# A change to a kernel

A Trainium2 kernel in raw Bass. Each change is traced through the code before it is run; then its result is given, and at the end why.

## The inputs

From the reference program:

~~~python
kernel_name = 'mk_seq_postln_d2_jaxref_r8_61a16f'
~~~

The reference program's inputs, by name, type and shape:

~~~text
L0_attn_hidden_states: float32 [4, 1024, 128]
L0_attn_Wq: float32 [128, 128]
L0_attn_Wk: float32 [128, 128]
L0_attn_Wv: float32 [128, 128]
L0_attn_conv_q: float32 [128, 4]
L0_attn_conv_k: float32 [128, 4]
L0_attn_conv_v: float32 [128, 4]
L0_attn_Wb: float32 [4, 128]
L0_attn_Wmix: float32 [4, 128]
L0_attn_norm_w: float32 [32]
L0_attn_Wo: float32 [128, 128]
L0_ffn_router_w: float32 [8, 128]
L0_ffn_w1: float32 [8, 256, 128]
L0_ffn_w2: float32 [8, 128, 256]
L1_attn_a_param: float32 [128]
L1_attn_w_in: float32 [8, 16, 16]
L1_attn_w_a: float32 [8, 16, 16]
L1_ffn_w1_w: float32 [512, 128]
L1_ffn_w1_s: float32 [512]
L1_ffn_w2_w: float32 [512, 128]
L1_ffn_w2_s: float32 [512]
L1_ffn_h1_w: float32 [512, 512]
L1_ffn_h1_s: float32 [512]
L1_ffn_h2_w: float32 [512, 512]
L1_ffn_h2_s: float32 [512]
L1_ffn_w3_w: float32 [128, 512]
L1_ffn_w3_s: float32 [128]
~~~

## The kernel

This version passes the check below. Parts that the changes do not touch are left out, as marked.

~~~python
from contextlib import ExitStack
import numpy as np
import concourse.bass as bass
import concourse.mybir as mybir
from concourse.alu_op_type import AluOpType as ALU
F32 = mybir.dt.float32
F32R = mybir.dt.float32r
U32 = mybir.dt.uint32
ACT = mybir.ActivationFunctionType
AX = mybir.AxisListType
B, L, D = 4, 1024, 128
NH, DK, C = 4, 32, 32
TOK = 128
NT = L // TOK
W = B * TOK
CN = TOK // C
CT = B * CN
NC = NT * CT
TAPS = 4
HALO = TAPS - 1
E, HID = 8, 256
HC = HID // 128
FF = 512
FC = FF // 128
# ... lines 25 to 29 left out
NPACK = 6
C_ID, C_MEAN, C_HEAD, C_CAUSAL, C_EYE, C_SEL = 0, 128, 256, 384, 416, 448
N_CONST = C_SEL + E
V_S1, V_S2, V_HS1, V_HS2, V_S3, V_NORM, V_AP = 0, 4, 8, 12, 16, 17, 18
V_EPS, V_L2E, N_VEC = 19, 20, 21
def build(nc, io):
    ctx = ExitStack()
    with ctx:
# ... lines 38 to 53 left out
        cst = sb("cst", [128, N_CONST])
        vec = sb("vec", [128, N_VEC])
# ... lines 56 to 60 left out
        sel = sb("sel", [40, E], F32R)
        wsm = sb("wsm", [128, 5, 128])
# ... lines 63 to 67 left out
        hst = sb("hst", [128, B])
        spv = sb("spv", [128, 12])
        gtT = sb("gtT", [64, W], F32R)
# ... lines 71 to 78 left out
        m1, m2, m3, m4 = (sb(n, [128, W]) for n in ("m1", "m2", "m3", "m4"))
# ... lines 80 to 84 left out
        tb = sb("tb", [128, B, CN, C])
        at_texp = top[0]
        texp = sb("texp", [128, 2, B, NH, C])
        spread = sb("spread", [128, 8, NH, C])
        sexp = sb("sexp", [128, B, NH, DK])
# ... lines 90 to 94 left out
        fbh = sb("fbh", [128, FC, W], F32R); fbl = sb("fbl", [128, FC, W], F32R)
# ... lines 96 to 99 left out
        wqkv = over("wqkv", [128, 3, 128], F32, temps)
        conv = over("conv", [128, 3, TAPS, 128], F32, temps + 2048)
        tmpv = over("tmpv", [128, 768], F32, temps)
        tmpg = over("tmpg", [128, 256], F32, temps + 4096)
        wtap = over("wtap", [128, 3, TAPS, 128], F32, at_wm)
        wtaph = over("wtaph", [128, 3, TAPS, 128], F32R, at_fa)
        wtapl = over("wtapl", [128, 3, TAPS, 128], F32R, at_fa + 6144)
        stg = over("stg", [128, WM], F32, at_x)
        kkc = over("kkc", [128, NC, C], F32, at_fb)
        ttc = over("ttc", [128, NC, C], F32, at_fa)
# ... lines 110 to 122 left out
        O_G, O_U, O_H1, O_H2, O_W3 = 0, FF, 2 * FF, 2 * FF + FC * FF, 2 * FF + 2 * FC * FF
# ... lines 124 to 136 left out
        S = {n: sem(n) for n in names}
# ... lines 138 to 146 left out
        CREDIT.update(qn_done=2, kq_done=3, gram_read=3, gram_done=3, ss_done=3, v_done=2, pk_stored=17, qkv_proj=4,
                      qkv_act=3)
# ... lines 149 to 151 left out
        V, A, P, G = nc.vector, nc.scalar, nc.tensor, nc.gpsimd
        def rep(ap, axis, n):
            shape = list(ap.shape)
            shape[axis] = n
            return ap.broadcast_to(shape)
        def heads(n):
            return rep(cst[:, C_HEAD:C_HEAD + 128].rearrange("p (o h c) -> p o h c", o=1, h=NH), 1, n)
        def f32(ap):
            return ap.bitcast(F32)
# ... lines 161 to 190 left out
        def _(sp):
            def load_x(t):
                sp.dma_start(xt[:, :, :], io["xh"][:, bass.ds(t * B, B), :]).then_inc(S["x_in"], 16)
            def load_tb(t):
                sp.dma_start(tb[:, :, :, :].rearrange("p b n c -> p (b n) c"),
                             io["tt"][:, bass.ds(t * CT, CT), :]).then_inc(S["tb_in"], 16)
            def load_tile(t):
                sp.wait_ge(*after("y1", t))
                load_x(t)
                sp.wait_ge(*after("o_ready", t))
                sp.dma_start(pk[:, :, 1:, :], io["pack"][:, bass.ds(t * CT, CT), :, :]).then_inc(S["pk_loaded"], 16)
                load_tb(t)
# ... lines 203 to 216 stand in the diff
            def next_x(t):
                sp.wait_ge(*after("qkv_proj", 3 * (t - 1) + 1))
                load_x(t)
            def stage1(t, s):
                if not isinstance(t, int) or t + 1 < NT:
                    load_ws(t + 1)
                if not isinstance(t, int) or t + 2 < NT:
                    next_x(t + 2)
                sp.wait_ge(*after("gram_read", 2 * t + 2))
                sp.wait_ge(*after("pk_stored", 16 * t))
                sp.dma_start(io["pack"][:, bass.ds(t * CT, CT), :, :], pks[s][:, :, 1:, :]).then_inc(S["pk_stored"], 16)
            load_ws(0)
            next_x(1)
            tiles_of_stage1(sp, stage1)
            sp.wait_ge(*after("kq_done", 2 * NT))
            sp.dma_start(stg[:, :], io["wm"]).then_inc(S["wm_in"], 16)
            sp.wait_ge(*after("qkv_proj", 3 * NT))
            load_x(0)
            sp.wait_ge(*after("pk_stored", 16 * NT))
            sp.dma_start(pk[:, :, 1:, :], io["pack"][:, 0:CT, :, :]).then_inc(S["pk_loaded"], 16)
# ... lines 237 to 243 stand in the diff
                if a is not None and (not isinstance(a, int) or a < NT - 1):
                    load_tile(a + 1)
                if l is not None:
                    store_out(l)
            schedule(sp, dense, tails)
            sp.wait_ge(*after("out_stored", 16 * NT))
        @block.tensor
        def _(pe):
            def mm(out, lhsT, rhs, start=True, stop=True, skip=False):
                return P.matmul(out, lhsT, rhs, start=start, stop=stop, skip_group_check=skip)
            def mm3(out, wh, wl, xh, xl, start=True, stop=True):
                mm(out, wh, xl, start=start, stop=False)
                mm(out, wl, xh, start=False, stop=False)
                return mm(out, wh, xh, start=False, stop=stop)
            def flat(ap):
                return ap.rearrange("p h c -> p (h c)")
            def project(t, s):
                pe.wait_ge(S["x_in"], 16 * t + 16)
                pe.wait_ge(*after("bt_ready", t))
                mm(by_seq(bank[3][:, :]), wsm[:, 0, :], xv).then_inc(S["beta_proj"], 1)
                pe.wait_ge(S["xt_ready"], t + 1)
                for m in range(3):
                    pe.wait_ge(*after("qkv_act", 3 * (t - 1) + m + 1))
                    for k in range(TAPS):
                        i = mm3(by_seq(bank[m][:, :]), wtaph[:, m, k, :], wtapl[:, m, k, :],
                                xsh[s][:, :, k:k + TOK], xsl[s][:, :, k:k + TOK], start=k == 0, stop=k == TAPS - 1)
# ... lines 270 to 284 left out
            pe.wait_ge(S["w_in"], 32)
            pe.wait_ge(S["wtap_done"], 1)
            def stage1(t, s):
                squares(t, s)
                if not isinstance(t, int) or t + 1 < NT:
# ... lines 290 to 295 stand in the diff
                if g >= 2:
                    pe.wait_ge(S["kkt_read"], g - 1)
                for j in range(4):
                    i = P.transpose(bank[g % 2][:, j * 128:(j + 1) * 128], kkc[:, :, 4 * g + j], ident)
                i.then_inc(S["kkt_done"], 1)
# ... lines 301 to 303 left out
            for g in range(8):
                if g >= 2:
                    pe.wait_ge(S["tt_read"], g - 1)
# ... lines 307 to 309 left out
            pe.wait_ge(S["tt_read"], 8)
            pe.wait_ge(S["s_zero"], 1)
# ... lines 312 to 314 left out
            def mean_product(n, t, src, bk):
                pe.wait_ge(*after("y" + n, t + 1))
                mm(bank[bk][:, :], mean_w, src[:, :]).then_inc(S["mu" + n], 1)
            def var_product(n, t, src, bk):
                pe.wait_ge(S["sq" + n], t + 1)
                mm(bank[bk][:, :], mean_w, src[:, :]).then_inc(S["var" + n], 1)
            def delta_wu(t, n):
# ... lines 322 to 324 left out
                for b in range(B):
                    i = mm(bank[0][:, b * 64:(b + 1) * 64], flat(texp[:, n % 2, b, :, :]),
# ... lines 327 to 355 left out
            def gate_rows(t, e):
                pe.wait_ge(*after("gt_ready", t + 1))
                pe.wait_ge(*after("gb_ready", E * t + e))
                mm(bank[7][:, :], sel[0:40, e:e + 1].broadcast_to([40, 128]), gtT[0:40, :]).then_inc(S["gbp_done"], 1)
# ... lines 360 to 369 left out
            def dense(m, a, f):
# ... lines 371 to 374 left out
                for e in range(E):
# ... lines 376 to 384 left out
                    if f is not None and e == 1:
                        mean_product("4", f, f1, 3)
                    if a is not None and e == 4:
# ... lines 388 to 390 left out
                        mm(by_seq(bank[3][:, :]), wsm[:, 1, :], xv).then_inc(S["mixl_done"], 1)
# ... lines 392 to 395 left out
                    if f is not None and e == E - 1:
                        if a is not None:
                            pe.wait_ge(*after("mix_act", a + 1))
                        var_product("4", f, f2, 3)
# ... lines 400 to 408 left out
            def glu(f, c):
                o = 4 + 2 * (c % 2)
                pe.wait_ge(*after("g_act", FC * f + max(c - 1, 0)))
                g, u = O_G + c * 128, O_U + c * 128
# ... lines 413 to 420 stand in the diff
                        pe.wait_ge(S["h1_act"], FC * f + p + 1)
                    w = base + c * FF + p * 128
                    i = mm3(bank[4 + p][:, :], wfh[:, w:w + 128], wfl[:, w:w + 128], xh[:, c, :], xl[:, c, :],
                            start=c == 0, stop=c == FC - 1)
                    if c == FC - 1:
                        i.then_inc(S[done], 1)
            def tails(f, m, a, l):
# ... lines 428 to 432 left out
                if m is not None:
                    mean_product("2", m, m1, 0)
# ... lines 435 to 445 left out
                if m is not None:
                    var_product("2", m, m2, 1)
                if f is not None:
# ... lines 449 to 451 left out
                    hidden(f, 0, O_H1, fah, fal, "fa_ready", "h1_done")
                    pe.wait_ge(*after("glu_f", FC * f + FC))
                if a is not None:
# ... lines 455 to 457 left out
                    mm(bank[3][:, :], wsm[:, 2, :], a3[:, :]).then_inc(S["wo_done"], 1)
                if m is not None:
                    pe.wait_ge(S["x2"], m + 1)
                    mm(bank[0][:, :], wsm[:, 3, :], x2[:, :]).then_inc(S["lru_proj"], 1)
                    mm(bank[1][:, :], wsm[:, 4, :], x2[:, :]).then_inc(S["lru_proj"], 1)
                if a is not None:
                    pe.wait_ge(S["ors_done"], 2 * a + 2)
                    mean_product("1", a, a1, 2)
                if f is not None:
                    hidden(f, 2, O_H1, fah, fal, "fa_ready", "h1_done")
# ... lines 468 to 482 stand in the diff
                    pe.wait_ge(S["gate_ready"], a + 1)
# ... lines 484 to 491 stand in the diff
                    pe.wait_ge(*after("d3", m + 1))
                    pe.wait_ge(*after("rs3", 2 * m + 1))
            schedule(pe, dense, tails)
        @block.scalar
# ... lines 496 to 504 stand in the diff
                for m in range(3):
                    dst = act_kqv[s][m]
                    act.wait_ge(*after("qkv_proj", 3 * t + m + 1))
                    act.wait_ge(*(after("kq_done", 2 * (t - 1)) if m < 2 else after("v_done", t - 1)))
                    A.activation(dst[:, :], bank[m][:, :], ACT.Silu).then_inc(S["qkv_act"], 1)
                    if m < 2:
                        act.wait_ge(*after("qkv_act", 3 * t + m + 1))
                        act.wait_ge(*after("ss_done", 2 * (t - 1)))
                        A.activation(squ[s][m][:, :], dst[:, :], ACT.Square).then_inc(S["sq_done"], 1)
                act.wait_ge(*after("beta_proj", t + 1))
                act.wait_ge(*after("beta_tmp", t))
                A.activation(gb[:, 0, :], bank[3][:, :], ACT.Tanh, scale=0.5).then_inc(S["bt_ready"], 1)
                for m in range(2):
                    act.wait_ge(*after("ss_done", 2 * t + m + 1))
                    act.wait_ge(*after("kq_done", 2 * (t - 1)))
                    A.activation(rnorm[s][m], bank[4 + m][:, :], ACT.Ln, bias=l2e).then_inc(S["rs_ln"], 1)
                for m in range(2):
                    act.wait_ge(*after("rs_ln", 2 * t + m + 1))
# ... lines 523 to 529 stand in the diff
                             ACT.Copy).then_inc(S["kkt_read"], 1)
            act.wait_ge(S["wm_in"], 16)
            act.wait_ge(*after("pk_stored", 16 * NT))
            act.wait_ge(*after("v_done", NT))
            for g in range(2):
                c = slice(g * WM // 2, (g + 1) * WM // 2)
                A.activation(wmh[:, c], stg[:, c], ACT.Copy).then_inc(S["wm_hi"], 1)
            def square(n, t, src, dst):
                act.wait_ge(*after("d" + n, t + 1) if n in "134" else (S["d" + n], t + 1))
                A.activation(dst[:, :], src[:, :], ACT.Square).then_inc(S["sq" + n], 1)
            def rstd_ln(n, t, bk, dst):
                act.wait_ge(S["var" + n], t + 1)
                A.activation(dst[:, :], bank[bk][:, :], ACT.Ln, bias=eps).then_inc(S["rs" + n], 1)
            def rstd_exp(n, t, dst):
                act.wait_ge(*after("rs" + n, 2 * t + 1) if n in "34" else (S["rs" + n], 2 * t + 1))
                A.activation(dst[:, :], dst[:, :], ACT.Exp, scale=-0.5).then_inc(S["rs" + n], 1)
            def dense(m, a, f):
                for e in range(E):
                    if m is not None:
# ... lines 549 to 554 left out
                        A.activation(hf[:, 0, :], bank[4][:, :], ACT.Gelu).then_inc(S["gelu_done"], 1)
                        act.wait_ge(*after("dn_done", E * m + max(e - 1, 0)))
                        A.activation(fbh[:, s, :], bank[4][:, :], ACT.Gelu).then_inc(S["gelu_done"], 1)
# ... lines 558 to 561 left out
                        A.activation(hf[:, 1, :], bank[5][:, :], ACT.Gelu).then_inc(S["gelu_done"], 1)
                        act.wait_ge(S["gbp_done"], k + 1)
                        act.wait_ge(*after("yg_ready", E * m + max(e - 1, 0)))
                        A.activation(gb[:, e % 2, :], bank[7][:, :], ACT.Copy).then_inc(S["gb_ready"], 1)
                    if a is not None and e == 5:
                        act.wait_ge(S["mixl_done"], a + 1)
                        act.wait_ge(*after("x1", a))
                        A.activation(a4[:, :], bank[3][:, :], ACT.Tanh, scale=0.5).then_inc(S["mix_act"], 1)
                    if f is not None and e == 3:
                        square("4", f, f1, f2)
            def silu(f, c):
                act.wait_ge(S["g_done"], FC * f + c + 1)
                act.wait_ge(*after("glu_f", FC * f + max(c - 1, 0)))
                A.activation(gb[:, c % 2, :], bank[4 + 2 * (c % 2)][:, :], ACT.Silu,
                             scale=vec[:, V_S1 + c:V_S1 + c + 1]).then_inc(S["g_act"], 1)
            def gelu(f, o, done, acted, v, free, n):
                act.wait_ge(S[done], FC * f + o + 1 + (1 if done in START else 0))
# ... lines 579 to 586 left out
            def gelu2(f, o):
                if o < 2:
                    gelu(f, o, "h2_done", "h2_act", V_HS2, "fb_ready", FC * f + 3 + o)
                else:
                    gelu(f, o, "h2_done", "h2_act", V_HS2, "f2_ready", FC * f + o - 1)
            def tails(f, m, a, l):
                F_, M_, A_, L_ = f is not None, m is not None, a is not None, l is not None
# ... lines 594 to 596 left out
                if A_:
                    act.wait_ge(*after("o_ready", a + 1))
                    A.activation(a2[:, :], a1[:, :], ACT.Square).then_inc(S["osq_done"], 1)
# ... lines 600 to 606 left out
                if A_:
                    act.wait_ge(S["oss_done"], a + 1)
                    A.activation(a5[:, :], bank[2][:, :], ACT.Ln, scale=1.0 / DK, bias=eps).then_inc(S["ors_done"], 1)
# ... lines 610 to 613 left out
                if A_:
                    act.wait_ge(S["ors_done"], 2 * a + 1)
                    A.activation(a5[:, :], a5[:, :], ACT.Exp, scale=-0.5).then_inc(S["ors_done"], 1)
# ... lines 617 to 620 left out
                if F_:
                    gelu1(f, 0)
                    gelu1(f, 1)
                if M_:
                    act.wait_ge(S["x2"], m + 1)
                    act.wait_ge(S["lru_proj"], 2 * m + 1)
                    A.activation(m1[:, :], bank[0][:, :], ACT.Tanh, scale=0.5).then_inc(S["lru_t"], 1)
                    act.wait_ge(S["lru_proj"], 2 * m + 2)
                    A.activation(m2[:, :], bank[1][:, :], ACT.Tanh, scale=0.5).then_inc(S["lru_t"], 1)
                if A_:
                    square("1", a, a1, a2)
                if A_ or M_:
                    A.preload_act_table_set(LN_EXP)
                if M_:
                    act.wait_ge(S["lru_t"], 2 * m + 2)
                    A.activation(m4[:, :], m2[:, :], ACT.Exp, scale=spv[:, 11:12], bias=spv[:, 11:12])\
                        .then_inc(S["lru_a"], 1)
                    A.activation(m3[:, :], m2[:, :], ACT.Exp, scale=spv[:, 10:11], bias=spv[:, 10:11])\
                        .then_inc(S["lru_a"], 1)
                    act.wait_ge(S["lru_m"], m + 1)
                    A.activation(m4[:, :], m4[:, :], ACT.Ln, scale=-1.0).then_inc(S["lru_l"], 1)
                    act.wait_ge(S["lru_l"], m + 1)
                    A.activation(m4[:, :], m4[:, :], ACT.Exp, scale=0.5).then_inc(S["lru_mult"], 1)
# ... lines 644 to 646 left out
                if F_:
                    gelu1(f, 2)
                    gelu1(f, 3)
                if M_:
                    square("3", m, m1, m2)
                if F_:
                    gelu2(f, 0)
                    gelu2(f, 1)
# ... lines 655 to 679 stand in the diff
                    pool.wait_ge(*after("gram_done", 2 * t + g - 1))
                    G.tensor_tensor(kspread[g][:, :, :, :], rep(pks[s][:, g * 8:(g + 1) * 8, SK:SK + 1, :], 2, NH),
                                    heads(8), ALU.mult).then_inc(S["kexp_done"], 1)
                pool.wait_ge(S["ws_hi"], t + 1)
                cs = bass.ds(t * WCH, WCH)
                G.tensor_tensor(wfl[:, cs], ws[:, :], f32(wfh[:, cs]), ALU.subtract).then_inc(S["ws_lo"], 1)
# ... lines 686 to 688 left out
            for j in range(C - 1):
                n, k = C - 1 - j, j + 1
                a = rep(apm[:, j, 3:4, j + 1:C].rearrange("p h (i o) -> p h i o", o=1), 3, k)
                r = rep(tpm[:, 3:4, j:j + 1, 0:k], 2, n)
                m = tmpg[:, 0:n * k].rearrange("p (h i k) -> p h i k", h=1, i=n)
                if j:
                    pool.wait_ge(S["tg_step"], j)
                G.tensor_tensor(m, a, r, ALU.mult).then_inc(S["tg_mul"], 1)
                pool.wait_ge(S["tg_mul"], j + 1)
                o = tpm[:, 3:4, j + 1:C, 0:k]
                G.tensor_tensor(o, o, m, ALU.subtract).then_inc(S["tg_step"], 1)
# ... lines 700 to 708 stand in the diff
                    if m is not None:
                        k = E * m + e
                        pool.wait_ge(S["hi1"], k + 1)
                        s = (e % 2) * HC + 1
                        G.tensor_tensor(fbl[:, s, :], hf[:, 1, :], f32(fbh[:, s, :]), ALU.subtract)\
                            .then_inc(S["lo1"], 1)
                        if e:
# ... lines 716 to 720 left out
                            G.tensor_tensor(acc[:, :], (x1 if e == 1 else acc)[:, :], yg[:, (e - 1) % 2, :], ALU.add)\
# ... lines 722 to 724 left out
            def tails(f, m, a, l):
                if f is not None:
                    for c in range(FC):
                        pool.wait_ge(S["glu_hi"], FC * f + c + 1)
                        G.tensor_tensor(fal[:, c, :], hf[:, c % 2, :], f32(fah[:, c, :]), ALU.subtract)\
                            .then_inc(S["fa_ready"], 1)
                    for o in range(FC):
                        pool.wait_ge(S["h1_hi"], FC * f + o + 1)
                        G.tensor_tensor(fbl[:, o, :], hf[:, o % 2, :], f32(fbh[:, o, :]), ALU.subtract)\
                            .then_inc(S["fb_ready"], 1)
                    for o in range(FC):
                        pool.wait_ge(S["h2_hi"], FC * f + o + 1)
                        G.tensor_tensor(fal[:, o, :], hf[:, o % 2, :], f32(fah[:, o, :]), ALU.subtract)\
                            .then_inc(S["f2_ready"], 1)
                if a is not None and (not isinstance(a, int) or a < NT - 1):
                    t_spread(a + 1, 0)
                    t_spread(a + 1, 1)
            t_spread(0, 0)
            t_spread(0, 1)
            schedule(pool, dense, tails)
# ... lines 745 to 779 stand in the diff
                V.tensor_copy(xsh[s][:, :, :], xt[:, :, :]).then_inc(S["xt_hi"], 1)
                dve.wait_ge(S["xt_hi"], t + 1)
                tt(xsl[s][:, :, :], xt[:, :, :], f32(xsh[s][:, :, :]), ALU.subtract).then_inc(S["xt_ready"], 1)
            def stage1(t, s):
                p = pks[s]
# ... lines 785 to 787 left out
                for m, src in enumerate((k, q)):
                    dve.wait_ge(*after("rs_act", 2 * t + m + 1))
                    tt(p[:, :, SK + m, :], by_chunk(src[:, :]), by_chunk(rnorm[s][m]), ALU.mult)\
                        .then_inc(S["kq_done"], 1)
                dve.wait_ge(*after("kq_done", 2 * t + 1))
                V.transpose(p[:, :, SKT, :], p[:, :, SK, :]).then_inc(S["qn_done"], 1)
                dve.wait_ge(*after("qkv_act", 3 * t + 3))
                V.transpose(p[:, :, SVT, :], by_chunk(v[:, :])).then_inc(S["kv_tok"], 1)
                V.tensor_copy(p[:, :, SV, :], by_chunk(v[:, :])).then_inc(S["v_done"], 1)
                dve.wait_ge(*after("bt_ready", t + 1))
                V.transpose(yg[:, 0, :], gb[:, 0, :]).then_inc(S["beta_tmp"], 1)
                dve.wait_ge(*after("beta_tmp", t + 1))
                ts(beta_tok[:, bass.ds(t * CT, CT)], yg[:, 0, 0:W:C], 0.5, 0.5, ALU.mult, ALU.add)\
                    .then_inc(S["beta_tok_done"], 1)
                if not isinstance(t, int) or t + 2 < NT:
                    split_x(t + 2, s)
                dve.wait_ge(S["beta_tok_done"], t + 1)
                for g in range(2):
                    bk = bank[6 + g][:, :].rearrange("p (c s i) -> p c s i", c=8, s=2)
                    dve.wait_ge(*after("gram_done", 2 * t + g + 1))
                    tt(p[:, g * 8:(g + 1) * 8, SATT, :], bk[:, :, 1, :],
                       rep(causal.rearrange("p (o i) -> p o i", o=1), 1, 8), ALU.mult)
                    tt(kkc[:, bass.ds(t * CT + g * 8, 8), :], bk[:, :, 0, :],
                       rep(beta_tok[:, bass.ds(t * CT + g * 8, 8)].rearrange("p (c o) -> p c o", o=1), 2, C),
# ... lines 812 to 818 stand in the diff
            for h in range(NH):
                i = V.memset(opt[:, h * C:C * NH * C:NH * C + 1], 1.0)
            i.then_inc(S["tinit"], 1)
            dve.wait_ge(S["kkt_read"], 8)
            dve.wait_ge(S["tinit"], 2)
            for j in range(C - 1):
                n, k = C - 1 - j, j + 1
                a = rep(apm[:, j, 0:3, j + 1:C].rearrange("p h (i o) -> p h i o", o=1), 3, k)
                r = rep(tpm[:, 0:3, j:j + 1, 0:k], 2, n)
# ... lines 828 to 830 left out
                tt(m, a, r, ALU.mult).then_inc(S["tv_mul"], 1)
                dve.wait_ge(S["tv_mul"], j + 1)
                o = tpm[:, 0:3, j + 1:C, 0:k]
                tt(o, o, m, ALU.subtract).then_inc(S["tv_step"], 1)
            for g in range(8):
                dve.wait_ge(S["tt_done"], g + 1)
                tt(ttc[:, :, 4 * g:4 * g + 4].rearrange("p c i -> p i c"),
                   bank[g % 2][:, :].rearrange("p (i c) -> p i c", i=4),
                   rep(beta_tok[:, :].rearrange("p (o c) -> p o c", o=1), 1, 4), ALU.mult).then_inc(S["tt_read"], 1)
            def centre(n, t, buf, bk):
                dve.wait_ge(S["mu" + n], t + 1)
                tt(buf[:, :], buf[:, :], bank[bk][:, :], ALU.subtract).then_inc(S["d" + n], 1)
            def scale(n, t, buf, rs, out):
                dve.wait_ge(*after("rs" + n, 2 * t + 2) if n in "34" else (S["rs" + n], 2 * t + 2))
                return tt(out[:, :], buf[:, :], rs[:, :], ALU.mult)
            def delta_spread(t, n):
# ... lines 847 to 849 left out
                tt(spread[:, :, :, :], rep(bank[0][:, 0:256].rearrange("p (s o c) -> p s o c", s=8, o=1), 2, NH),
                   heads(8), ALU.mult).then_inc(S["wu_ready"], 1)
            def delta_qp(t, n):
# ... lines 853 to 855 left out
                tt(qpc[:, :, 0, :], pk[:, n:CT:CN, SQ, :], bk[:, :, 0, :], ALU.subtract).then_inc(S["qp_step"], 1)
                tt(qpc[:, :, 1, :], rep(eye.rearrange("p (o c) -> p o c", o=1), 1, B), bk[:, :, 1, :],
                   ALU.subtract).then_inc(S["qp_step"], 1)
# ... lines 859 to 867 left out
            def gated(m, e):
# ... lines 869 to 872 left out
                tt(yg[:, e % 2, :], bank[6][:, :], gb[:, e % 2, :], ALU.mult).then_inc(S["yg_ready"], 1)
            def dense(m, a, f):
                if a is not None:
                    delta_spread(a, 0)
                for e in range(E):
                    if m is not None:
# ... lines 879 to 882 left out
                        tt(fbl[:, s, :], hf[:, 0, :], f32(fbh[:, s, :]), ALU.subtract).then_inc(S["lo0"], 1)
                        dve.wait_ge(*after("gelu_done", 3 * k + 3))
                        V.tensor_copy(fbh[:, s + 1, :], hf[:, 1, :]).then_inc(S["hi1"], 1)
# ... lines 886 to 892 left out
                    if e == 0:
                        x = m - 1 if m is not None else f + 1 if f is not None else NT
                        if not isinstance(x, int) or 0 <= x < NT:
                            if f is not None:
                                dve.wait_ge(*after("y4", f + 1))
                            scale("3", x, m1, m3, x3).then_inc(S["x3_hi"], 1)
                            dve.wait_ge(S["x3_hi"], 2 * x + 1)
                            V.tensor_copy(x3h[:, :], x3[:, :]).then_inc(S["x3_hi"], 1)
                            dve.wait_ge(S["x3_hi"], 2 * x + 2)
                            tt(x3l[:, :], x3[:, :], f32(x3h[:, :]), ALU.subtract).then_inc(S["x3_ready"], 1)
# ... lines 903 to 908 left out
                if a is not None:
                    vT = pk[:, :, SV, :]
                    dve.wait_ge(*after("o_copied", CN * a + CN))
                    tt(by_chunk(a3[:, :]), by_chunk(oT[:, :]), vT, ALU.subtract).then_inc(S["mix_o"], 1)
                    dve.wait_ge(*after("mix_act", a + 1))
                    dve.wait_ge(S["mix_o"], 2 * a + 1)
                    stt(a3[:, :], a4[:, :], 1.0, a3[:, :], ALU.add, ALU.mult).then_inc(S["mix_o"], 1)
                    dve.wait_ge(S["mix_o"], 2 * a + 2)
                    stt(by_chunk(a1[:, :]), by_chunk(a3[:, :]), 0.5, vT, ALU.mult, ALU.add).then_inc(S["o_ready"], 1)
                if m is not None:
# ... lines 919 to 921 left out
                    tt(m1[:, :], acc[:, :], yg[:, (E - 1) % 2, :], ALU.add).then_inc(S["y2"], 1)
            def tails(f, m, a, l):
                F_, M_, A_, L_ = f is not None, m is not None, a is not None, l is not None
                def glu(c):
# ... lines 926 to 931 left out
                    stt(hf[:, c % 2, :], bank[5 + 2 * (c % 2)][:, :], vec[:, V_S2 + c:V_S2 + c + 1],
                        gb[:, c % 2, :], ALU.mult, ALU.mult).then_inc(S["glu_f"], 1)
                    dve.wait_ge(*after("glu_f", k + 1))
                    V.tensor_copy(fah[:, c, :], hf[:, c % 2, :]).then_inc(S["glu_hi"], 1)
                def hi(o, acted, done, dst, used, n):
                    dve.wait_ge(S[acted], FC * f + o + 1)
                    dve.wait_ge(*after(used, n))
                    V.tensor_copy(dst[:, o, :], hf[:, o % 2, :]).then_inc(S[done], 1)
                def hi1(o):
                    if F_:
                        hi(o, "h1_act", "h1_hi", fbh, "h2_done", FC * f)
# ... lines 943 to 953 left out
                if A_:
                    dve.wait_ge(S["ors_done"], 2 * a + 2)
                    stt(a3[:, :], a1[:, :], vec[:, V_NORM:V_NORM + 1], a5[:, :], ALU.mult, ALU.mult)\
                        .then_inc(S["og_done"], 1)
                if M_:
                    scale("2", m, m1, m3, x2).then_inc(S["x2"], 1)
                if L_:
                    scale("4", l, f1, f3, f1).then_inc(S["x4"], 1)
                hi1(0)
                hi1(1)
                if A_:
                    dve.wait_ge(S["wo_done"], a + 1)
                    tt(by_seq(a1[:, :]), by_seq(bank[3][:, :]), xv, ALU.add).then_inc(S["y1"], 1)
                    centre("1", a, a1, 2)
                if M_:
                    dve.wait_ge(S["lru_t"], 2 * m + 1)
                    stt(m1[:, :], m1[:, :], 1.0, x2[:, :], ALU.add, ALU.mult).then_inc(S["lru_gx"], 1)
                    dve.wait_ge(S["lru_a"], 2 * m + 1)
                    ts(m4[:, :], m4[:, :], 1.0, -1e-19, ALU.subtract, ALU.min).then_inc(S["lru_m"], 1)
                    dve.wait_ge(S["lru_mult"], m + 1)
                    dve.wait_ge(S["lru_gx"], m + 1)
                    stt(m1[:, :], m1[:, :], 0.5, m4[:, :], ALU.mult, ALU.mult).then_inc(S["lru_b"], 1)
                    dve.wait_ge(S["lru_b"], m + 1)
                    dve.wait_ge(*after("hst_ready", m))
                    for b in range(B):
                        c = slice(b * TOK, (b + 1) * TOK)
                        i = V.tensor_tensor_scan(m2[:, c], m3[:, c], m1[:, c], hst[:, b:b + 1], ALU.mult, ALU.add)
                    i.then_inc(S["lru_scan"], 1)
                    dve.wait_ge(S["lru_scan"], m + 1)
                    V.tensor_copy(hst[:, :], m2[:, TOK - 1:W:TOK]).then_inc(S["hst_ready"], 1)
                    tt(m1[:, :], m2[:, :], x2[:, :], ALU.add).then_inc(S["y3"], 1)
                if A_:
                    dve.wait_ge(*after("gelu_done", 3 * E * a))
                    scale("1", a, a1, a4, x1).then_inc(S["x1_hi"], 1)
                    dve.wait_ge(S["x1_hi"], 2 * a + 1)
                    V.tensor_copy(x1h[:, :], x1[:, :]).then_inc(S["x1_hi"], 1)
# ... lines 990 to 998 stand in the diff
                        .then_inc(S["lg_ready"], 1)
                    dve.wait_ge(*after("lg_ready", a + 1))
                    V.memset(mf[:, :, :], 0.0)
                    for b in range(B):
                        i = V.max(mx[:, b, :], lg[:, b, :])
                    i.then_inc(S["tk1"], 1)
                    dve.wait_ge(S["tk1"], a + 1)
                    tt(gw[:, :, 1], mx[:, :, 0], mx[:, :, 1], ALU.subtract).then_inc(S["tk3"], 1)
                    for b in range(B):
                        i = V.max_index(mi[:, b, :], mx[:, b, :], lg[:, b, :])
                    i.then_inc(S["tk2"], 1)
                    dve.wait_ge(S["tk2"], a + 1)
                    V.tensor_copy(mf[:, :, :], mi[:, :, 0:2]).then_inc(S["tk4"], 1)
                    dve.wait_ge(S["tk4"], a + 1)
                    for s in range(2):
                        i = tt(gt2[:, :, s, :], rep(iota[:, :].rearrange("p (o e) -> p o e", o=1), 1, B),
                               rep(mf[:, :, s:s + 1], 2, E), ALU.is_equal)
# ... lines 1016 to 1018 left out
                if A_:
                    dve.wait_ge(S["th_done"], a + 1)
                    ts(gw[:, :, 1], gw[:, :, 0], -0.5, 0.5, ALU.mult, ALU.add).then_inc(S["tk6"], 1)
                    dve.wait_ge(S["tk6"], 2 * a + 1)
                    ts(gw[:, :, 0], gw[:, :, 0], 0.5, 0.5, ALU.mult, ALU.add).then_inc(S["tk6"], 1)
                    dve.wait_ge(S["tk6"], 2 * a + 2)
                    dve.wait_ge(S["tk5"], a + 1)
                    for s in range(2):
                        i = tt(gt2[:, :, s, :], gt2[:, :, s, :], rep(gw[:, :, s:s + 1], 2, E), ALU.mult)
                    i.then_inc(S["tk7"], 1)
                    dve.wait_ge(S["tk7"], a + 1)
                    tt(gate[:, :, :], gt2[:, :, 0, :], gt2[:, :, 1, :], ALU.add).then_inc(S["gate_ready"], 1)
                hi2(2)
                hi2(3)
                if A_:
                    dve.wait_ge(S["gtp_done"], a + 1)
                    V.tensor_copy(gtT[0:E, :], bank[3][0:E, :]).then_inc(S["gt_hi"], 1)
                    dve.wait_ge(S["gt_hi"], a + 1)
                    tt(gtT[32:32 + E, :], bank[3][0:E, :], f32(gtT[0:E, :]), ALU.subtract).then_inc(S["gt_ready"], 1)
            schedule(dve, dense, tails)
def _layout(a):
    f = lambda n: np.asarray(a[n], dtype=np.float32)
    T = lambda m: np.ascontiguousarray(m.T)
    x = f("L0_attn_hidden_states")
    xp = np.pad(x, ((0, 0), (HALO, 0), (0, 0)))
    xh = np.stack([xp[b, t * TOK:t * TOK + TOK + HALO].T for t in range(NT) for b in range(B)], axis=1)
    order = ("k", "q", "v")
    wqkv = np.stack([f(f"L0_attn_W{m}").T for m in order], axis=1)
    conv = np.stack([np.broadcast_to(f(f"L0_attn_conv_{m}").T[None], (128, TAPS, 128)) for m in order], axis=1)
    rep = lambda m: np.repeat(m, DK, axis=0).T
# ... lines 1049 to 1054 left out
    wsm = np.stack([rep(f("L0_attn_Wb")), rep(f("L0_attn_Wmix")), f("L0_attn_Wo").T,
                    blocks(f("L1_attn_w_in")), blocks(f("L1_attn_w_a"))], axis=1)
    p = np.arange(128)
    cst = np.zeros((128, N_CONST), np.float32)
# ... lines 1059 to 1065 left out
    vec = np.zeros((128, N_VEC), np.float32)
# ... lines 1067 to 1072 left out
    vec[:, V_NORM] = np.tile(f("L0_attn_norm_w"), NH)
# ... lines 1074 to 1084 left out
def program(nc, ins):
    io = {n: nc.dram_tensor(f"in_{n}", v.shape, F32, kind="ExternalInput").ap() for n, v in ins.items()}
    io["out"] = nc.dram_tensor("out_0", (128, NT * W), F32, kind="ExternalOutput").ap()
    io["pack"] = nc.dram_tensor("pack", (128, NC, NPACK - 1, C), F32, kind="Internal").ap()
    io["tt"] = nc.dram_tensor("tt", (128, NC, C), F32, kind="Internal").ap()
# ... lines 1090 to 1099 left out
~~~

## The check

Each version is built for the chip and then run in the instruction-level simulator with its race detector on. The run must end, and the outputs must be finite and agree with the reference within bounds. A version can fail by a data race, a semaphore race, a deadlock, NaN or inf, wrong values, a read of memory that it has not written, or a refusal by the build. The simulator fills memory that was never written with NaN and refuses most reads of bytes that still belong to an earlier tile.

## Change 1, to the kernel above

~~~diff
--- before.py
+++ after.py
@@ -203,14 +203,14 @@
             def store_out(t):
                 sp.wait_ge(*after("x4", t + 1))
                 sp.dma_start(io["out"][:, bass.ds(t * W, W)], f1[:, :]).then_inc(S["out_stored"], 16)
-            sp.dma_start(cst[:, :], io["cst"]).then_inc(S["cst_in"], 16)
             sp.dma_start(wqkv[:, :, :], io["wqkv"]).then_inc(S["conv_in"], 16)
             sp.dma_start(conv[:, :, :, :], io["conv"]).then_inc(S["conv_in"], 16)
+            load_x(0)
+            sp.dma_start(wsm[:, :, :], io["wsm"]).then_inc(S["w_in"], 16)
             sp.dma_start(vec[:, :], io["vec"]).then_inc(S["w_in"], 16)
-            sp.dma_start(wsm[:, :, :], io["wsm"]).then_inc(S["w_in"], 16)
+            sp.dma_start(cst[:, :], io["cst"]).then_inc(S["cst_in"], 16)
             sp.dma_start(wr[:, :], io["wr"]).then_inc(S["fw_in"], 16)
             sp.dma_start(iota[:, :], io["iota"]).then_inc(S["fw_in"], 16)
-            load_x(0)
             def load_ws(t):
                 sp.wait_ge(*after("ws_lo", t))
                 sp.dma_start(ws[:, :], io["wf"][:, bass.ds(t * WCH, WCH)]).then_inc(S["ws_in"], 16)
@@ -237,7 +237,6 @@
             sp.wait_ge(S["tt_read"], 8)
             sp.dma_start(io["tt"], ttc[:, :, :]).then_inc(S["tt_stored"], 16)
             sp.wait_ge(S["tt_stored"], 16)
-            load_tb(0)
             def dense(m, a, f):
                 pass
             def tails(f, m, a, l):
@@ -290,6 +289,7 @@
                     project(t + 1, 1 - s)
                 gram(t, s)
             project(0, 0)
+            pe.wait_ge(S["cst_in"], 16)
             tiles_of_stage1(pe, stage1)
             pe.wait_ge(*after("gram_read", 2 * NT))
             for g in range(8):
@@ -413,8 +413,8 @@
                 mm3(bank[o][:, :], wfh[:, g:g + 128], wfl[:, g:g + 128], x3h[:, :], x3l[:, :]).then_inc(S["g_done"], 1)
                 pe.wait_ge(*after("glu_f", FC * f + max(c - 1, 0)))
                 mm3(bank[o + 1][:, :], wfh[:, u:u + 128], wfl[:, u:u + 128], x3h[:, :], x3l[:, :]).then_inc(S["u_done"], 1)
-            def hidden(f, o, base, xh, xl, ready, done):
-                for c, p in [(c, p) for c in range(FC - 1) for p in (o, o + 1)] + [(FC - 1, o), (FC - 1, o + 1)]:
+            def hidden(f, o, base, xh, xl, ready, done, chunks=range(FC)):
+                for c, p in [(c, p) for c in chunks for p in (o, o + 1)]:
                     if o == 0 and p == 0:
                         pe.wait_ge(*after(ready, FC * f + c + 1))
                     if base == O_H2 and c == 0:
@@ -468,15 +468,19 @@
                 if a is not None:
                     var_product("1", a, a2, 3)
                 if f is not None:
-                    hidden(f, 0, O_H2, fbh, fbl, "fb_ready", "h2_done")
+                    hidden(f, 0, O_H2, fbh, fbl, "fb_ready", "h2_done", range(2))
+                if m is not None:
+                    pe.wait_ge(S["lru_t"], 2 * m + 2)
+                    mean_product("3", m, m1, 0)
                 if a is not None:
                     pe.wait_ge(*after("x1", a + 1))
                     for b in range(B):
                         i = mm(bank[2][:, b * E:(b + 1) * E], x1[:, b * TOK:(b + 1) * TOK], wr[:, :])
                     i.then_inc(S["r_done"], 1)
+                if f is not None:
+                    hidden(f, 0, O_H2, fbh, fbl, "fb_ready", "h2_done", range(2, FC))
                 if m is not None:
-                    pe.wait_ge(S["lru_t"], 2 * m + 2)
-                    mean_product("3", m, m1, 0)
+                    var_product("3", m, m2, 1)
                 if f is not None:
                     hidden(f, 2, O_H2, fbh, fbl, "fb_ready", "h2_done")
                 if a is not None:
@@ -484,8 +488,6 @@
                     for b in range(B):
                         i = mm(bank[3][0:E, b * TOK:(b + 1) * TOK], gate[:, b, :], ident)
                     i.then_inc(S["gtp_done"], 1)
-                if m is not None:
-                    var_product("3", m, m2, 1)
                 if f is not None:
                     pe.wait_ge(S["h2_act"], FC * f + FC)
                 if m is not None:
@@ -496,9 +498,6 @@
         def _(act):
             eps = vec[:, V_EPS:V_EPS + 1]
             l2e = vec[:, V_L2E:V_L2E + 1]
-            act.wait_ge(S["w_in"], 32)
-            act.wait_ge(S["sp_step"], 1)
-            A.activation(spv[:, 1:2], spv[:, 0:1], ACT.Exp, scale=-1.0).then_inc(S["sp_step"], 1)
             act.wait_ge(S["wtap_f"], 1)
             A.activation(wtaph[:, :, :, :], wtap[:, :, :, :], ACT.Copy).then_inc(S["wtap_hi"], 1)
             def stage1(t, s):
@@ -523,7 +522,10 @@
                     A.activation(rnorm[s][m], rnorm[s][m], ACT.Exp, scale=-0.5).then_inc(S["rs_act"], 1)
                 act.wait_ge(S["ws_in"], 16 * t + 16)
                 A.activation(wfh[:, bass.ds(t * WCH, WCH)], ws[:, :], ACT.Copy).then_inc(S["ws_hi"], 1)
+            act.wait_ge(S["w_in"], 32)
             tiles_of_stage1(act, stage1)
+            act.wait_ge(S["sp_step"], 1)
+            A.activation(spv[:, 1:2], spv[:, 0:1], ACT.Exp, scale=-1.0).then_inc(S["sp_step"], 1)
             for g in range(8):
                 act.wait_ge(S["kkt_done"], g + 1)
                 A.activation(apm[:, 4 * g:4 * g + 4, :, :].rearrange("p j h i -> p (j h i)"), bank[g % 2][:, :],
@@ -655,25 +657,19 @@
                 if A_:
                     act.wait_ge(S["tk3"], a + 1)
                     A.activation(gw[:, :, 0], gw[:, :, 1], ACT.Tanh, scale=0.5).then_inc(S["th_done"], 1)
-                if F_:
-                    gelu2(f, 2)
-                    gelu2(f, 3)
                 if M_:
                     A.preload_act_table_set(LN_EXP)
                     rstd_ln("3", m, 1, m3)
                     rstd_exp("3", m, m3)
+                if F_:
+                    gelu2(f, 2)
+                    gelu2(f, 3)
             schedule(act, dense, tails)
         @block.gpsimd
         def _(pool):
             for name, n in CREDIT.items():
                 pool.sem_inc(S[name], n)
             pool.wait_ge(S["cst_in"], 16)
-            pool.wait_ge(S["conv_in"], 32)
-            G.tensor_tensor(wtap[:, :, :, :], rep(wqkv[:, :, :].rearrange("p m (o n) -> p m o n", o=1), 2, TAPS),
-                            conv[:, :, :, :], ALU.mult).then_inc(S["wtap_f"], 1)
-            pool.wait_ge(S["wtap_hi"], 1)
-            G.tensor_tensor(wtapl[:, :, :, :], wtap[:, :, :, :], f32(wtaph[:, :, :, :]), ALU.subtract)\
-                .then_inc(S["wtap_done"], 1)
             def stage1(t, s):
                 for g in range(2):
                     pool.wait_ge(*after("kq_done", 2 * t + 1))
@@ -700,9 +696,14 @@
             pool.wait_ge(S["wm_hi"], 2)
             G.tensor_tensor(wml[:, :], stg[:, :], f32(wmh[:, :]), ALU.subtract).then_inc(S["wm_lo"], 1)
             def t_spread(a, n):
-                pool.wait_ge(S["tb_in"], 16 * a + 16)
+                if isinstance(a, int) and a == 0:
+                    pool.wait_ge(S["tt_read"], 8)
+                    src = ttc[:, 0:CT, :].rearrange("p (b n) c -> p b n c", b=B)
+                else:
+                    pool.wait_ge(S["tb_in"], 16 * a)
+                    src = tb
                 pool.wait_ge(*after("m2_done", CN * a + max(n - 1, 0)))
-                G.tensor_tensor(texp[:, n % 2, :, :, :], rep(tb[:, :, n:n + 1, :], 2, NH), heads(B), ALU.mult)\
+                G.tensor_tensor(texp[:, n % 2, :, :, :], rep(src[:, :, n:n + 1, :], 2, NH), heads(B), ALU.mult)\
                     .then_inc(S["texp_ready"], 1)
             def dense(m, a, f):
                 for e in range(E):
@@ -745,35 +746,11 @@
         @block.vector
         def _(dve):
             tt, ts, stt = V.tensor_tensor, V.tensor_scalar, V.scalar_tensor_tensor
-            dve.wait_ge(S["cst_in"], 16)
-            V.tensor_copy(sel[0:40, :], cst[0:40, C_SEL:C_SEL + E])
-            V.memset(f32(gtT[:, :]), 0.0)
-            V.memset(sexp[:, :, :, :], 0.0)
-            V.memset(hst[:, :], 0.0).then_inc(S["s_zero"], 1)
-            dve.wait_ge(S["w_in"], 32)
-            n_sp = [0]
-            ap = vec[:, V_AP:V_AP + 1]
-            def sp_op(i):
-                i.then_inc(S["sp_step"], 1)
-                n_sp[0] += 1
-                dve.wait_ge(S["sp_step"], n_sp[0])
-            col = lambda k: spv[:, k:k + 1]
-            stt(col(0), ap, -1.0, ap, ALU.mult, ALU.max).then_inc(S["sp_step"], 1)
-            n_sp[0] = 2
-            dve.wait_ge(S["sp_step"], 2)
-            sp_op(ts(col(2), col(1), 2.0, None, ALU.add))
-            sp_op(V.reciprocal(col(3), col(2)))
-            sp_op(tt(col(4), col(1), col(3), ALU.mult))
-            sp_op(tt(col(5), col(4), col(4), ALU.mult))
-            sp_op(ts(col(6), col(5), 1.0 / 17, 1.0 / 15, ALU.mult, ALU.add))
-            for k in (13, 11, 9, 7, 5, 3, 1):
-                sp_op(tt(col(7), col(6), col(5), ALU.mult))
-                sp_op(ts(col(6), col(7), 1.0 / k, None, ALU.add))
-            sp_op(tt(col(7), col(6), col(4), ALU.mult))
-            sp_op(ts(col(8), ap, 0.0, None, ALU.max))
-            sp_op(stt(col(9), col(7), 2.0, col(8), ALU.mult, ALU.add))
-            sp_op(ts(col(10), col(9), -4.0, None, ALU.mult))
-            sp_op(ts(col(11), col(9), -8.0, None, ALU.mult))
+            dve.wait_ge(S["conv_in"], 32)
+            tt(wtap[:, :, :, :], rep(wqkv[:, :, :].rearrange("p m (o n) -> p m o n", o=1), 2, TAPS),
+               conv[:, :, :, :], ALU.mult).then_inc(S["wtap_f"], 1)
+            dve.wait_ge(S["wtap_hi"], 1)
+            tt(wtapl[:, :, :, :], wtap[:, :, :, :], f32(wtaph[:, :, :, :]), ALU.subtract).then_inc(S["wtap_done"], 1)
             def split_x(t, s):
                 dve.wait_ge(S["x_in"], 16 * t + 16)
                 dve.wait_ge(*after("qkv_proj", 3 * (t - 1)))
@@ -812,7 +789,36 @@
                        ALU.mult).then_inc(S["gram_read"], 1)
             split_x(0, 0)
             split_x(1, 1)
+            dve.wait_ge(S["cst_in"], 16)
+            V.tensor_copy(sel[0:40, :], cst[0:40, C_SEL:C_SEL + E])
+            V.memset(f32(gtT[:, :]), 0.0)
+            V.memset(sexp[:, :, :, :], 0.0)
+            V.memset(hst[:, :], 0.0).then_inc(S["s_zero"], 1)
             tiles_of_stage1(dve, stage1)
+            dve.wait_ge(S["w_in"], 32)
+            n_sp = [0]
+            ap = vec[:, V_AP:V_AP + 1]
+            def sp_op(i):
+                i.then_inc(S["sp_step"], 1)
+                n_sp[0] += 1
+                dve.wait_ge(S["sp_step"], n_sp[0])
+            col = lambda k: spv[:, k:k + 1]
+            stt(col(0), ap, -1.0, ap, ALU.mult, ALU.max).then_inc(S["sp_step"], 1)
+            n_sp[0] = 2
+            dve.wait_ge(S["sp_step"], 2)
+            sp_op(ts(col(2), col(1), 2.0, None, ALU.add))
+            sp_op(V.reciprocal(col(3), col(2)))
+            sp_op(tt(col(4), col(1), col(3), ALU.mult))
+            sp_op(tt(col(5), col(4), col(4), ALU.mult))
+            sp_op(ts(col(6), col(5), 1.0 / 17, 1.0 / 15, ALU.mult, ALU.add))
+            for k in (13, 11, 9, 7, 5, 3, 1):
+                sp_op(tt(col(7), col(6), col(5), ALU.mult))
+                sp_op(ts(col(6), col(7), 1.0 / k, None, ALU.add))
+            sp_op(tt(col(7), col(6), col(4), ALU.mult))
+            sp_op(ts(col(8), ap, 0.0, None, ALU.max))
+            sp_op(stt(col(9), col(7), 2.0, col(8), ALU.mult, ALU.add))
+            sp_op(ts(col(10), col(9), -4.0, None, ALU.mult))
+            sp_op(ts(col(11), col(9), -8.0, None, ALU.mult))
             dve.wait_ge(S["kkt_done"], 8)
             V.memset(opt[:, :], 0.0).then_inc(S["tinit"], 1)
             dve.wait_ge(S["tinit"], 1)
@@ -990,9 +996,9 @@
                     dve.wait_ge(S["x1_hi"], 2 * a + 2)
                     tt(x1l[:, :], x1[:, :], f32(x1h[:, :]), ALU.subtract).then_inc(S["x1"], 1)
                 hi1(2)
-                hi1(3)
                 if M_:
                     centre("3", m, m1, 0)
+                hi1(3)
                 if A_:
                     dve.wait_ge(S["r_done"], a + 1)
                     V.tensor_copy(lg[:, :, :], bank[2][:, 0:B * E].rearrange("p (b e) -> p b e", b=B))\
~~~

### Trace

1. Hunks, in order.
 - SP prologue: `load_x(0)`, `wsm` and `cst` are reordered (x_in, w_in, cst_in).
 - SP: `load_tb(0)` is dropped (tb, tb_in).
 - PE: `cst_in` wait added after `project(0, 0)`.
 - PE: `hidden` takes `chunks` (banks 4 to 7).
 - PE tails: the first h2 group is split around `mean_product("3")` (bank 0) and the router matmuls (bank 2); `var_product("3")` (bank 1) moves up.
 - ACT: `w_in` wait and the `spv[:, 1:2]` Exp move later.
 - ACT tails: `rstd "3"` goes ahead of `gelu2(2)` and `gelu2(3)`.
 - Pool: the wtap products leave for DVE; `t_spread` for tile 0 reads `ttc`.
 - DVE: wtap products come first, the memsets follow the splits, the spv chain follows stage 1.
 - DVE tails: `centre("3")` precedes `hi1(3)`.

2. DMA reorder. `w_in` counts vec and wsm, and its users wait for 32, so the order inside the pair is irrelevant. `cst_in` counts one DMA. `x_in` reaches 16 for tile 0 as before, since `next_x(1)` still comes later on SP. No count changes.

3. Does anything read `cst` before its wait? `project(0, 0)` reads `wsm`, xv, `wtaph`, `wtapl`, `xsh`, `xsl`; PE waits `w_in` 32, `wtap_done` 1, `x_in` 16 and `xt_ready` 1. Squares come in stage1, behind the new `pe.wait_ge(S["cst_in"], 16)`. Pool keeps its own `cst_in` wait before `heads(8)`. DVE waits before `sel` and before `causal` in stage1. ACT reads `vec` through `l2e` in stage1, behind its relocated `w_in` 32. Every reader stays covered.

4. Does the start-up deadlock? DVE: conv_in 32, write wtap, inc `wtap_f`. ACT waits `wtap_f` 1, writes `wtaph`, inc `wtap_hi`. DVE writes `wtapl`, inc `wtap_done`, then `split_x(0, 0)` gives xt_ready 1. PE runs project(0), whose first qkv_proj lets SP do `load_x(1)`; DVE `split_x(1, 1)` then sees x_in 32. Pool has issued the credits before its first wait. Nothing in this chain waits on a later DVE instruction.

5. Operand legality and aliasing of wtap on DVE. `wtap` has free dims 3, 4, 128, so three free dims; both inputs lie in SBUF over 128 partitions from partition 0. The F32R output `wtapl` resembles `xsl`, which DVE writes in the same form. `wqkv` and `conv` lie over `temps`, later overwritten by `tmpv` (DVE, program order plus the waits of the chain) and `tmpg` (Pool). Pool's `tmpg` needs apm and tpm of the post-stage-1 solve, which DVE and ACT only produce after DVE's `wtap_hi` wait. `wmh` over wtap waits `v_done` NT, a DVE increment after the `wtapl` read.

6. The spv chain. DVE: `col(0)` brings sp_step to 1; ACT, after its stage1, waits 1 and brings it to 2; DVE waits 2 and proceeds with 3, 4 and so on. ACT's stage1 does not wait for DVE's spv chain, since DVE finishes its own stage1 first. ACT reads `spv[:, 10:12]` only after `lru_t`, which hangs on `x2` from DVE, issued after DVE's wait for the last sp_op. The memsets signal `s_zero`, and PE still waits for it before the dense part.

7. `t_spread` counts. SP now loads tb first for tile 1, giving tb_in 16; Pool for a=1 waits 16. For a=2, 32; for a=7, 112 with seven loads. The counts agree. Tile 0 uses `ttc[:, 0:CT, :]`, CT=16 as (b=4, n=4), the same `(b n)` order in which load_tb put `io["tt"]` columns 0 to 15. The slice `[128, 4, 1, 32]` broadcasts on axis 2 to 4 as before. Could a symbolic `a` equal 0? `schedule` is left out; the existing tests such as `a < NT - 1` on ints suggest peeled ends, and `t_spread(0, 0)` is literal.

8. Who orders `ttc`? DVE writes all of it with the eight `tt_read` increments; Pool waits for 8. `ttc` is 128·32·4 = 16 KiB at `at_fa`, where `fah`/`fal` later live. Tile 0's four spreads feed texp and then delta of tile 0; `fah` is first written by `glu` of f=0, which needs x3 of tile 0, hence its attention output, hence those spreads. The store into `io["tt"]` also reads `ttc`: SP waits tt_stored 16 before it issues tile 1's pack load. DVE work on tile 1 needs that load; `x = m - 1` at e==0 places x3 of tile 0 with m=1, whose y2 comes behind tile 1's attention. So `fah` follows the store as well.

9. texp is written earlier now: is its slot still in use? Pool has waited `wm_hi` 2, and ACT reached that only after `pk_stored` 16·NT and `v_done`. `tt_read` 8 follows all the PE transposes of the solve. Removing the tb_in wait thus loses no pack-store ordering. Overlays on `at_texp` are left out, but users of stage 1 and of the solve are behind these waits.

10. The split of `hidden`. First call c=0,1: (0,0),(0,1),(1,0),(1,1), start at c==0. Second c=2,3, stop and `h2_done` at c==3. The waits `fb_ready` FC·f+1 to +4 still come at o==0, p==0. Between them PE writes banks 0 and 2 only; `first_mm` clears bits of its own bank by the Trainium skill's PSUM page, so partial sums in banks 4 and 5 survive.

11. Tails deadlock by hand, f, m, a all present. PE h2 chunks 0,1 need `hi1(0)`, `hi1(1)` and Pool. mean 3 needs y3, which DVE issues before `hi1(2)`. Router needs x1, also before `hi1(2)`. DVE `hi1(2)` needs ACT `gelu1(2)`, from PE's earlier h1 group; `centre("3")` needs mu3, which waits for nothing after it on DVE; `hi1(3)` needs `gelu1(3)`, whose free wait is an earlier `fb_ready`. ACT then `square("3")` on d3, then `gelu2(0)` on h2_done after chunks 2,3, which need `hi1(3)`. PE var 3 needs sq3, done by ACT before `gelu2(0)`. No cycle so far.

12. Later part: PE hidden(2) needs h1 results only. ACT Tanh needs tk3 (DVE, on r_done). ACT `rstd "3"` needs var3, issued by PE before hidden(2). `gelu2(2)` needs `f2_ready` FC·f+1, from hi2(0); that call stands in left-out lines near the router code, and PE's gate product awaits DVE, not ACT's gelu2(2). PE finally waits `h2_act` FC, then d3 and rs3, all reachable.

13. Banks and buffers. Bank 0: mean 3 waits `lru_t` 2m+2, so both Tanh reads of banks 0 and 1 are over; var 3 in bank 1 follows on PE. The closing `rs3` 2·m+1 wait still protects bank 1, `d3` bank 0. `m3` is overwritten by Ln only after var3, behind the scan through y3 and d3. Gelu following Exp on ACT needs another table; stage1 mixes Silu, Ln and Exp without printed loads, and the Trainium skill says the compiler puts loads before activations that need them.

14. Weighing: no count, bank or buffer disagrees. The riskiest new access is Pool's direct read of `ttc` in t_spread, closed by `pool.wait_ge(S["tt_read"], 8)` on one side and, on the other, by the chain from those spreads through tile 0's attention output to x3 of tile 0. What remains open is hidden overlays and `schedule`. The forecast is a pass.

Verdict before the run: it passes the check (chance of passing: 86 in 100).

### Result

The version passed the check.

## Why change 1 passed

A near version failed with a data race:

~~~text
RaceCondition: Single-core race (core 0)
READ(cst_49) without proper synchronization with prior op WRITE(cst_49) that updates cst_in to 16, but this READ only waited on cst_in >= 0. The prior op is SDMA packets on HWDGE queue of SP (qSPDynamicHW) engines 0,1,2,3,4,5,6,7,8,9,10,11,12,13,14,15 (#5 on engine 0).
Prior Instruction I-135 :  SP DMACopy out=[dt.float32@cst_49_set:[[456, 128], [1, 456]]] in=[dt.float32@in_cst_set:[[456, 128], [1, 456]]] queue=qSPDynamicHW mode=Copy oob_is_err=True cce_op=AluOpType.bypass single_packet=False ant_dge_precooked=True  update:S[cst_in]+=16
[cut]
~~~

From that version to this one:

~~~diff
--- before.py
+++ after.py
@@ -290,4 +290,5 @@
                 gram(t, s)
             project(0, 0)
+            pe.wait_ge(S["cst_in"], 16)
             tiles_of_stage1(pe, stage1)
             pe.wait_ge(*after("gram_read", 2 * NT))
~~~

It holds because PE got its own wait. Before the change, PE waited `pe.wait_ge(S["wtap_done"], 1)`, and Pool raised `wtap_done` only after `pool.wait_ge(S["cst_in"], 16)`. That chain also carried the arrival of `cst`.

The change breaks it. DVE now makes the wtap products after `dve.wait_ge(S["conv_in"], 32)` and, for the second, `dve.wait_ge(S["wtap_hi"], 1)`; neither waits for `cst_in`, and DVE's own `cst_in` wait comes after the splits. SP now also issues the `cst` DMA after `vec`. So `wtap_done` says nothing about `cst`.

The line `pe.wait_ge(S["cst_in"], 16)` after `project(0, 0)` restores the order; the project code printed reads `wsm`, `wtaph`, `wtapl` and x, not `cst`.

The near version differs by that line only. Its message names a READ of `cst` that waited on `cst_in >= 0` against the SP DMACopy I-135 that raises it to 16. The reading instruction is cut off: likely PE's first stage-1 product, in left-out lines.

The rule comes from the message, and the Trainium skill agrees: only the full completion count shows that a DMA's data has landed. Order on a queue does not replace it.

The trace in hindsight. Step 3 decided it: it goes through each engine's reads and waits (for ACT it names only `vec`) and closes PE by the new wait. It does not say that the moved wtap products took away the old cover through Pool's `wtap_done`.

Step 14 names the `ttc` read as riskiest; the near run shows the `cst` wait was a place that breaks.

Among the steps resting on left-out lines: 3 (what `squares` reads), 5 (`wmh` over wtap), 7 (`schedule`, a symbolic tile 0), 8 and 9 (overlays), 11 (the free wait of `gelu1(3)`), 12 (place of `hi2(0)`). The pass settles these for the simulator only; a chip run is not run.

To carry over. When work that raises a semaphore moves to another engine, list what the old engine had waited for first, and check that each consumer that relied on that semaphore for one of those loads is still behind a wait for it, its own or one that the new engine makes before it raises the semaphore.
